# A change to a kernel

A Trainium2 kernel in raw Bass. Each change is traced through the code before it is run; then its result is given, and at the end why.

## The inputs

From the reference program:

~~~python
kernel_name = 'mk_adaln_d1_jaxref_r8_b117b3'
~~~

The reference program's inputs, by name, type and shape:

~~~text
L0_attn_input_states: float32 [4, 512, 512]
L0_attn_in_proj_w: float32 [18560, 512]
L0_attn_conv_w: float32 [10240, 1, 4]
L0_attn_conv_b: float32 [10240]
L0_attn_dt_bias: float32 [128]
L0_attn_A_log: float32 [128]
L0_attn_D: float32 [128]
L0_attn_norm_w: float32 [8192]
L0_attn_out_w: float32 [512, 8192]
L0_ffn_W_base: float32 [512, 512]
L0_ffn_b_base: float32 [512]
L0_ffn_W_router: float32 [8, 512]
L0_ffn_lora_A: float32 [8, 16, 512]
L0_ffn_lora_B: float32 [8, 512, 16]
L0_c: float32 [4, 512]
L0_wmod: float32 [512, 3072]
~~~

## The kernel

This version passes the check below. Parts that the changes do not touch are left out, as marked.

~~~python
from contextlib import ExitStack
import concourse.bass as bass
from concourse import mybir
F32 = mybir.dt.float32
F16 = mybir.dt.float16
BF16 = mybir.dt.bfloat16
U32 = mybir.dt.uint32
ALU = mybir.AluOpType
ACT = mybir.ActivationFunctionType
AX = mybir.AxisListType
P = 128
NB, L, D = 4, 512, 512
KT = D // P
NC = L // P
NTILE = NB * NC
H, HP, NS, NG = 128, 64, 128, 8
HG = H // NG
HH = HG // 2
CH = HH * HP
GC = 2 * CH
XB = GC // P
JB, JC = XB, XB + 1
NA = XB + 2
INTER = H * HP
NE, R = 8, 16
EPS_LN = 1e-5
EPS_RMS = 1e-5
WS = 64.0
SS = 16.0
XS = 16.0
FAR = 1.0e30
ABLK = [[0, 1, 2], [3, 4, 5], [6, 7], [8, 9]]
APOS, GPOS = {}, {}
# ... lines 34 to 42 left out
BPU = _n
GPOS_LAST = {(t, h): 2 * t + h for t in range(NC) for h in range(2)}
TORD = []
# ... lines 46 to 52 left out
TQ = {}
for _q, _it in enumerate(TORD):
    TQ[_it if _it[1] != "x" else ("x", _it[2])] = _q
TPU = len(TORD)
TPRO = NA
TQ_LAST = {(t, k): 3 * t + i for t in range(NC + 1) for i, k in enumerate(("g0", "g1", "s"))}
TQ_LAST[(NC, "g0")], TQ_LAST[(NC, "g1")] = 3 * NC - 1, 3 * NC
WXSLOTS = 3
WXCNT = [len([j for j in range(NA) if j % WXSLOTS == k]) for k in range(WXSLOTS)]
def per_unit(g, k, b, c):
    return g * (NB * k) + (k * b + c)
def build(nc, x_in, wx_in, wg_in, wdt_in, cw_in, cb_in, dtb_in, alog_in, d_in, nw_in, wo_in,
          wb_in, bb_in, wlr_in, lb_in, c_in, wmod_in, out):
    with ExitStack() as ctx:
        def sb(name, shape, dt=F32):
            return ctx.enter_context(nc.sbuf_tensor(name, shape, dt))
        def sem(name):
            return ctx.enter_context(nc.semaphore(name))
        cum_dram = nc.dram_tensor("cum_dram", [NTILE, H, P], F32, kind="Internal").ap()
        cols_dram = nc.dram_tensor("cols_dram", [NTILE, P, NG, 4 * HG], F32, kind="Internal").ap()
        acc_dram = nc.dram_tensor("acc_dram", [NTILE, P, D], F32, kind="Internal").ap()
        gate_dram = nc.dram_tensor("gate_dram", [2, NB, D], F32, kind="Internal").ap()
# ... lines 75 to 85 left out
        BT = sb("BT", [P, L])
        CT = sb("CT", [P, L])
# ... lines 88 to 103 left out
        gT_lo = sb("gT_lo", [P, XB, P], F16)
        contrib = sb("contrib", [P, 2, D])
        sc = sb("sc", [P, P])
        ident = sb("ident", [P, P])
# ... lines 108 to 139 left out
        f_x1, f_x, f_xn = f_slot[0:4] + f_slot[12:14], f_slot[4:6] + f_slot[14:16], f_slot[6:8]
        NX1, NX = len(f_x1), len(f_x)
        f_hT = [v.rearrange("p (k n) -> p k n", k=KT) for v in f_slot[8:10]]
        f_o = f_slot[10:12]
        LR = H + NE
# ... lines 145 to 147 left out
        f_bb = raw[:, 3104:3104 + D]
        f_gab = [z, th]
        f_hw = [sg[:, i * H:(i + 1) * H] for i in range(2)]
        f_hwT = [yin[:, i * P:(i + 1) * P] for i in range(2)]
        banks = [ctx.enter_context(nc.psum_tensor(f"bank{i}", [P, 512], F32)) for i in range(8)]
# ... lines 153 to 169 left out
        wxhi_done, wx_split = sem("wxhi_done"), sem("wx_split")
        raw_ld, wghi_done, wg_split, wohi_done, wo_split = (sem(n) for n in ("raw_loaded", "wghi_done", "wg_split", "wohi_done", "wo_split"))
        nw_ld, nw_ready = sem("nw_loaded"), sem("nw_ready")
        dec_ld = [sem(f"dec_loaded{i}") for i in range(2)]
        cols_ld = [sem(f"cols_loaded{i}") for i in range(2)]
        sel_done, exp_done, s_done = (sem(n) for n in ("sel_done", "exp_done", "s_done"))
        shi_done, slo_done, xhi_done, xlo_done = (sem(n) for n in ("shi_done", "slo_done", "xhi_done", "xlo_done"))
        xdt_done, xw_done, xd_done, ysum_done = (sem(n) for n in ("xdt_done", "xw_done", "xd_done", "ysum_done"))
        inter_done, states_done, intra_done, yin_done = (sem(n) for n in ("inter_done", "states_done", "intra_done", "yin_done"))
        state_scaled, state_ready = sem("state_scaled"), sem("state_ready")
        yall_done, thg_done, gm_done, sq_done = (sem(n) for n in ("yall_done", "thg_done", "gm_done", "sq_done"))
        rs_step, rstd_done, gn_done, ghi_done = (sem(n) for n in ("rs_step", "rstd_done", "gn_done", "ghi_done"))
        pool_passed = sem("pool_passed")
        out_done, out_evac = sem("out_done"), sem("out_evac")
        acc_st = [sem(f"acc_stored{i}") for i in range(2)]
        fw_ld = sem("ffn_weights_loaded")
        f_ld = [sem(f"ffn_tile_loaded{i}") for i in range(NX)]
        fgab_ld = [sem(f"ffn_gates_loaded{i}") for i in range(2)]
        fx_step = sem("fx_step")
        fxm_done, fx1_done, fbn_done, fmv_done, fve_done, flnr_done, fxn_done, fT_done, fh_done = (
            sem(n) for n in ("fxm_done", "fx1_done", "fbn_done", "fmv_done", "fve_done", "flnr_done", "fxn_done", "fT_done", "fh_done"))
        flr_done, fbase_done, frt_step, fexp_done, fhw_done, fhwT_ps, fhwT_done, fo_ps, fo1_done, fom_done, fo_done = (
            sem(n) for n in ("flr_done", "fbase_done", "frt_step", "fexp_done", "fhw_done", "fhwT_ps", "fhwT_done", "fo_ps", "fo1_done", "fom_done", "fo_done"))
        out_st = [sem(f"out_stored{i}") for i in range(2)]
        block = ctx.enter_context(nc.Block())
        def heads(ap, n):
            return ap.unsqueeze(2).to_broadcast([P, HH, n])
        def hview(ap, n):
            return ap.rearrange("p (h n) -> p h n", n=n)
        def col(par, t, arr, h):
            o = arr * HG + h * HH
            return cols[:, par, t, o:o + HH]
        def conv_w(j, k):
            return conv_c[:, j * 4 + k:j * 4 + k + 1]
        def conv_b(j):
            return conv_c[:, NA * 4 + j:NA * 4 + j + 1]
        def tq(last, key):
            return (TQ_LAST if last else TQ)[key]
        def gpos(last, t, h):
            return (GPOS_LAST if last else GPOS)[(t, h)]
        def wx_load(sp, g, j):
            need = (g + 1) * NA + (0 if j < WXSLOTS else j - WXSLOTS + 1)
            if not (isinstance(need, int) and need <= 0):
                sp.wait_ge(wx_split, need)
            sp.dma_start(wx_raw[:, j % WXSLOTS, :], wx_in[g + 1, j]).then_inc(wx_ld[j % WXSLOTS], 16)
        def raw_load(sp, src, q):
            n = KT * GC // 4
            sp.dma_start(raw[:, q * n:(q + 1) * n], src[:, q * n:(q + 1) * n]).then_inc(raw_ld, 16)
        def cols_load(sp, g, b):
            gn, bn_ = (g + 1, 0) if b == NB - 1 else (g, b + 1)
            par = (b + 1) % 2
            tiles = slice(bn_ * NC, (bn_ + 1) * NC)
            sp.dma_start(cols[:, par, :, :], cols_dram[tiles, :, gn, :].rearrange("t p c -> p t c")).then_inc(cols_ld[par], 16)
            sp.dma_start(cdec[:, par, :, :], cols_dram[tiles, P - 1, gn, 2 * HG:3 * HG].partition_broadcast(P)).then_inc(cols_ld[par], 16)
            sp.dma_start(dcol[:, par, :], d_in[gn].partition_broadcast(P)).then_inc(cols_ld[par], 16)
        def dec_load(sp, g, b, t, h):
            t2, b2, g2 = t + 1, b, g
            if t2 == NC:
                t2, b2 = 0, b + 1
            if b2 == NB:
                b2, g2 = 0, g + 1
            src = cum_dram.rearrange("t (g f h) i -> t g f (h i)", g=NG, f=2)[b2 * NC + t2, g2, h, :]
            sp.dma_start(dec[:, h, :], src.partition_broadcast(P)).then_inc(dec_ld[h], 16)
        def sp_group(sp, g, last_group):
            for b in range(NB):
                for t in range(NC):
# ... lines 236 to 255 left out
                    if last_group and (b, t) == (1, 0):
                        sp.wait_ge(wo_split, g * XB + XB)
                        for dst, src in ((f_wb, wb_in), (f_wlr, wlr_in), (f_lb, lb_in), (f_bb, bb_in.partition_broadcast(P))):
                            sp.dma_start(dst, src).then_inc(fw_ld, 16)
                    if (b, t) == (0, 0):
# ... lines 261 to 270 left out
        def _(sp):
# ... lines 272 to 285 left out
            for i, m in enumerate((2, 5)):
                for k in range(KT):
                    with nc.allow_non_contiguous_dma(reason="a column of 4-byte elements, once"):
                        sp.dma_start(gate_dram[i, :, k * P:(k + 1) * P].rearrange("b p -> p b"),
                                     mod_sb[:, m * KT + k, :]).then_inc(gate_st, 16)
            for b in (2, 3):
# ... lines 292 to 297 left out
            for j in range(NA):
                wx_load(sp, -1, j)
            for i in range(NTILE):
                sp.wait_ge(colst_done, i + 1)
                sp.dma_start(cols_dram[i], colst[:, i % 2, :, :]).then_inc(cols_st[i % 2], 16)
            sp.wait_ge(cum_st, 16)
            for i in range(2):
                sp.wait_ge(cols_st[i], 16 * NTILE // 2)
            cols_load(sp, 0, -1)
            for h in range(2):
                dec_load(sp, 0, -1, NC - 1, h)
            with sp.Fori(0, NG - 1) as g:
                sp_group(sp, g, False)
            sp_group(sp, NG - 1, True)
            sp.wait_ge(xd_done, NG * NB * 2 * NC - 2 * NC)
            sp.wait_ge(xc_done, NG * NB * NA)
            sp.wait_ge(gate_st, 16 * 2 * KT)
            for i in range(NTILE + NX):
                if i < NTILE:
                    if i % NC == 0:
                        b = i // NC
                        if b >= 2:
                            sp.wait_ge(fo_done, NC * (b - 1))
                        for m in range(2):
                            sp.dma_start(f_gab[b % 2][:, m, :], gate_dram[m, b].partition_broadcast(P)).then_inc(fgab_ld[b % 2], 16)
                    if i == 2:
                        sp.wait_ge(xd_done, NG * NB * 2 * NC)
                    if i >= NX:
                        sp.wait_ge(fx1_done, i - NX + 1)
                    if i >= NX1:
                        sp.wait_ge(fo_done, i - NX1 + 1)
                    n_step = (NG - 1) * NTILE + i + 1
                    sp.wait_ge(acc_st[n_step % 2], 16 * (n_step // 2 + 2))
                    sp.dma_start(f_x1[i % NX1], acc_dram[i]).then_inc(f_ld[i % NX], 16)
                    sp.dma_start(f_x[i % NX], x_in[i // NC, (i % NC) * P:(i % NC + 1) * P, :]).then_inc(f_ld[i % NX], 16)
                if i >= NX:
                    j = i - NX
                    sp.wait_ge(fo_done, j + 1)
                    sp.dma_start(out[j // NC, (j % NC) * P:(j % NC + 1) * P, :], f_o[j % 2]).then_inc(out_st[j % 2], 16)
            for i in range(2):
                sp.wait_ge(out_st[i], 16 * NTILE // 2)
        @block.tensor
        def _(pe):
            mm, tr = nc.tensor.matmul, nc.tensor.transpose
            def three(out_ap, pairs, n_k):
                for k in range(n_k):
                    ah, al, bh, bl = pairs(k)
                    mm(out_ap, ah, bh, start=(k == 0), stop=False)
                    mm(out_ap, ah, bl, start=False, stop=False)
                    last = mm(out_ap, al, bh, start=False, stop=(k == n_k - 1))
                return last
            def a_block(g, b, j, pos):
                need = per_unit(g, BPU, b, pos - 3 + NA + 1)
                if not (isinstance(need, int) and need <= 0):
                    pe.wait_ge(blk_free, need)
                if b in (-1, NB - 1):
                    pe.wait_ge(wx_split, (g * NA + NA + j + 1) if b == NB - 1 else j + 1)
                s0 = ((b + 1) % NB) * L
                three(proj[pos % 3][:, :], lambda k: (wx_hi[:, j, k, :], wx_lo[:, j, k, :], hT_hi[:, k, s0:s0 + L], hT_lo[:, k, s0:s0 + L]),
                      KT).then_inc(blk_done, 1)
            def x_transposes(g, b, j, local):
                need = per_unit(g, TPU, b, TPRO + local)
                pe.wait_ge(xc_done, per_unit(g, NA, b, NA + j + 1))
                if not (isinstance(need, int) and need <= 0):
                    pe.wait_ge(t_free, need)
                src = BT[:] if j == JB else z[:, j % 2, :]
                for t in range(NC):
                    r = tr(tbank[:, t * P:(t + 1) * P], src[:, t * P:(t + 1) * P], ident[:])
                r.then_inc(t_done, 1)
            def scores(g, b, t, local, last):
                if t == NC:
                    pe.wait_ge(xc_done, per_unit(g, NA, b, 2 * NA))
                    t = 0
                pe.wait_ge(t_free, per_unit(g, TPU, b, TPRO + local))
                mm(tbank[:, 0:P], BT[:, t * P:(t + 1) * P], CT[:, t * P:(t + 1) * P], start=True, stop=True).then_inc(t_done, 1)
            def g_transposes(g, b, t, h, local):
                pe.wait_ge(t_free, per_unit(g, TPU, b, TPRO + local))
                if h == 0:
                    pe.wait_ge(gn_done, per_unit(g, NC, b, t + 1))
                for c in range(NC):
                    r = tr(tbank[:, c * P:(c + 1) * P], g_sb[:, h * CH + c * P:h * CH + (c + 1) * P], ident[:])
                r.then_inc(t_done, 1)
# ... lines 380 to 390 left out
            def inter(g, b, t, h):
                pe.wait_ge(state_ready, per_unit(g, 6, b, 2 * (t - 1) + h + 1))
                if (t, h) != (1, 0):
                    pe.wait_ge(yin_done, per_unit(g, 6, b, 2 * (t - 1) + h))
                mm(ibank[:, :], CT[:, t * P:(t + 1) * P], state[:, h * CH:(h + 1) * CH], start=True, stop=True).then_inc(inter_done, 1)
            def states(g, b, t, h):
                if h == 0 and t == 0:
                    pe.wait_ge(t_free, per_unit(g, TPU, b, TPRO - TPU + TQ[("x", JB)] + 1))
                pe.wait_ge(xw_done, per_unit(g, 6, b, 2 * t + h + 1))
                if (t, h) != (0, 0):
                    pe.wait_ge(state_ready, per_unit(g, 6, b, 2 * t + h))
                mm(sbank[:, :], Btok[:, t, :], xw[:, h, :], start=True, stop=True).then_inc(states_done, 1)
            def intra(g, b, t, h):
                i = per_unit(g, 2 * NC, b, 2 * t + h)
                pe.wait_ge(slo_done, i + 1)
                pe.wait_ge(xlo_done, i + 1)
                if h == 1:
                    pe.wait_ge(yall_done, i)
                for k in range(HH):
                    sl, xl = slice(k * P, (k + 1) * P), slice(k * HP, (k + 1) * HP)
                    r = three(ybank[:, xl], lambda _: (s_hi[:, h, sl], s_lo[:, h, sl], xdt_hi[:, h, xl], xdt_lo[:, h, xl]), 1)
                r.then_inc(intra_done, 1)
            def gate_block(g, b, t, h, last):
                pos = gpos(last, t, h)
                pe.wait_ge(blk_free, per_unit(g, BPU, b, pos - 3 + NA + 1))
                if (b, t) == (0, 0):
                    pe.wait_ge(wg_split, g * 2 + h + 1)
                s0 = b * L + t * P
                three(proj[pos % 3][:, :], lambda k: (hT_hi[:, k, s0:s0 + P], hT_lo[:, k, s0:s0 + P], wg_hi[:, k, h * CH:(h + 1) * CH], wg_lo[:, k, h * CH:(h + 1) * CH]),
                      KT).then_inc(blk_done, 1)
# ... lines 421 to 490 left out
            def group(g, last_group):
                for b in range(NB):
                    for t in range(NC):
                        step(g, b, t, last_group and b == NB - 1)
            with pe.Fori(0, NG - 1) as g:
                group(g, False)
            group(NG - 1, True)
            for h in range(2):
                g_transposes(NG - 1, NB - 1, NC, h, TQ_LAST[(NC, f"g{h}")])
            out_product(NG - 1, NB - 1, NC, True, None)
            def f_transposes(i):
                pe.wait_ge(fxn_done, i + 1)
                if i >= 2:
                    pe.wait_ge(fh_done, KT * (i - 1))
                for k in range(KT):
                    r = tr([tbank, ybank][i % 2][:, k * P:(k + 1) * P], f_xn[i % 2][:, k * P:(k + 1) * P], ident[:])
                r.then_inc(fT_done, 1)
            pe.wait_ge(fw_ld, 64)
            pe.wait_ge(out_evac, NG * NTILE + 1)
            f_transposes(0)
            for i in range(NTILE + 1):
                if i + 1 < NTILE:
                    f_transposes(i + 1)
                if i < NTILE:
                    pe.wait_ge(fh_done, KT * (i + 1))
                    if i >= 2:
                        pe.wait_ge(fhw_done, i - 1)
                    for k in range(KT):
                        r = mm([ibank, sbank][i % 2][:, 0:LR], f_hT[i % 2][:, k, :], f_wlr[:, k, :], start=(k == 0), stop=(k == KT - 1))
                    r.then_inc(flr_done, 1)
                if i >= 1:
                    pe.wait_ge(fhw_done, i)
                    if i >= 2:
                        pe.wait_ge(fhwT_done, i - 1)
                    tr(obank[:, 0:P], f_hw[(i - 1) % 2], ident[:]).then_inc(fhwT_ps, 1)
                if i < NTILE:
                    if i >= 3:
                        pe.wait_ge(fo1_done, i - 2)
                    for k in range(KT):
                        r = mm(proj[i % 3][:, :], f_hT[i % 2][:, k, :], f_wb[:, k, :], start=(k == 0), stop=False)
                    r.then_inc(fbase_done, 1)
                if i >= 1:
                    pe.wait_ge(fhwT_done, i)
                    mm(proj[(i - 1) % 3][:, :], f_hwT[(i - 1) % 2], f_lb, start=False, stop=True).then_inc(fo_ps, 1)
        @block.scalar
        def _(act):
            A = nc.scalar.activation
            def tap0(g, b, j, pos):
                m = per_unit(g, NA, b, NA + j)
                if j >= 2:
                    need = per_unit(g, TPU, b, TPRO + (TPU - TPRO + j - 2 if b < 0 else TQ[("x", j - 2)]) + 1)
                    act.wait_ge(t_done, need)
                elif b >= 0:
# ... lines 544 to 550 left out
            def tanh(g, b, j, pos):
                act.wait_ge(blk_free, per_unit(g, BPU, b, pos + NA + 1))
                A(th[:, j % 2, :], z[:, j % 2, :], ACT.Tanh).then_inc(th_done, 1)
            def x_evac(g, b, j, local):
                act.wait_ge(t_done, per_unit(g, TPU, b, TPRO + local + 1))
                src = tbank[:, :].rearrange("p (t n) -> p t n", t=NC)
                dst = Btok[:] if j == JB else xtok[:, (b + 1) % 2, :, j * P:(j + 1) * P]
                A(dst, src, ACT.Copy).then_inc(t_free, 1)
            def scores_evac(g, b, local):
                act.wait_ge(t_done, per_unit(g, TPU, b, TPRO + local + 1))
                A(sc[:], tbank[:, 0:P], ACT.Copy, scale=SS).then_inc(t_free, 1)
            def gT_head(g, b, t, h, local):
                act.wait_ge(t_done, per_unit(g, TPU, b, TPRO + local + 1))
                A(gT_hi[:, h * NC:(h + 1) * NC, :].rearrange("p c n -> p (c n)"), tbank[:, :], ACT.Copy).then_inc(ghi_done, 1)
            def gate_tanh(g, b, t, h, last):
                pos = gpos(last, t, h)
                if last:
                    prev = 2 * (t - 1) + h if t else GPOS[(NC - 1, h)] - BPU
                else:
                    prev = GPOS[(t - 1, h)] if t else GPOS[(NC - 1, h)] - BPU
                if last or t or b or not isinstance(g, int):
                    act.wait_ge(blk_free, per_unit(g, BPU, b, prev + NA + 1))
                act.wait_ge(blk_done, per_unit(g, BPU, b, pos + NA + 1))
                A(thg[:, h, :], proj[pos % 3][:, :], ACT.Tanh, scale=0.5 / WS).then_inc(thg_done, 1)
            def squares(g, b, t, h):
                i = per_unit(g, 2 * NC, b, 2 * t + h)
                if h == 1:
                    act.wait_ge(sq_done, i)
                act.wait_ge(gm_done, i + 1)
                A(junk, g_sb[:, h * CH:(h + 1) * CH], ACT.Square, accum_out=sumsq[:, h:h + 1]).then_inc(sq_done, 1)
            def decay(g, b, t, h):
                t2, b2 = (t + 1, b) if t < NC - 1 else (0, b + 1)
                act.wait_ge(sel_done, per_unit(g, 2 * NC, b, 2 * t + 2 + h + 1))
                if t2 == 0:
                    act.wait_ge(cols_ld[b2 % 2], 48 * (g * 2 + b2 // 2 + 1))
                minus_cum = col(b2 % 2, t2, 0, h)
                for k in range(HH):
                    r = A(dec[:, h, k * P:(k + 1) * P], dec[:, h, k * P:(k + 1) * P], ACT.Exp, bias=minus_cum[:, k:k + 1], scale=-1.0)
                r.then_inc(exp_done, 1)
            def s_head(g, b, t, h):
                i = per_unit(g, 2 * NC, b, 2 * t + h)
                act.wait_ge(s_done, i + 1)
                if not (isinstance(i, int) and i < 2):
                    act.wait_ge(intra_done, i - 1)
                A(s_hi[:, h, :], dec[:, h, :], ACT.Copy).then_inc(shi_done, 1)
            def x_head(g, b, t, h):
                i = per_unit(g, 2 * NC, b, 2 * t + h)
                act.wait_ge(xdt_done, i + 1)
                if not (isinstance(i, int) and i < 2):
                    act.wait_ge(intra_done, i - 1)
                A(xdt_hi[:, h, :], xdt[:], ACT.Copy).then_inc(xhi_done, 1)
            def weight_heads(g, b, t, last_group):
                if (b, t) == (0, 1):
                    for k in range(XB // 2, XB):
                        wo_head(g, k)
                if not last_group and (b, t) in ((2, 1), (2, 2), (2, 3), (3, 0)):
                    for j in ABLK[(t - 1) % NC]:
                        wx_head(g, j)
                if not last_group and (b, t) == (3, 3):
                    wg_head(g, 0)
            def step(g, b, t, last_group):
# ... lines 612 to 649 left out
                act.wait_ge(out_done, per_unit(g, NC, b, t + 1))
                act.wait_ge(acc_st[t % 2], 16 * per_unit(g, 2, b, t // 2 + 1))
                A(contrib[:, t % 2, :], obank[:, :], ACT.Copy, scale=1.0 / WS).then_inc(out_evac, 1)
                if a and a[1] != JC:
                    x_evac(g, b, a[1], TQ[("x", a[1])])
                if len(a) > 2:
                    tap0(g, b, a[2], APOS[a[2]])
            def wx_head(g, j):
                act.wait_ge(wx_ld[j % WXSLOTS], ((g + 1) * WXCNT[j % WXSLOTS] + j // WXSLOTS + 1) * 16)
                if not (isinstance(g, int) and g < 0):
                    act.wait_ge(blk_done, per_unit(g, BPU, 2, APOS[j] + NA + 1))
                A(wx_hi[:, j, :, :].rearrange("p k n -> p (k n)"), wx_raw[:, j % WXSLOTS, :], ACT.Copy, scale=WS).then_inc(wxhi_done, 1)
            def wg_head(g, h):
                act.wait_ge(raw_ld, g * 128 + 192)
                if not (isinstance(g, int) and g < 0):
                    act.wait_ge(blk_done, per_unit(g, BPU, NB - 1, GPOS[(NC - 1, h)] + NA + 1))
                rv = raw[:].rearrange("p (k n) -> p k n", k=KT)
                A(wg_hi[:, :, h * CH:(h + 1) * CH], rv[:, :, h * CH:(h + 1) * CH], ACT.Copy, scale=WS).then_inc(wghi_done, 1)
            def wo_head(g, k):
                if k == 0:
                    act.wait_ge(raw_ld, g * 128 + 128)
                    act.wait_ge(nw_ready, g + 1)
                A(wo_hi[:, k, :], raw[:, k * D:(k + 1) * D], ACT.Copy, scale=nw64[:, k:k + 1]).then_inc(wohi_done, 1)
            def group(g, last_group):
                for b in range(NB):
                    for t in range(NC):
                        step(g, b, t, last_group)
                        if (b, t) == (0, 0):
                            for k in range(XB // 2):
                                wo_head(g, k)
                if not last_group:
                    wg_head(g, 1)
# ... lines 682 to 728 left out
            group(NG - 1, True)
            for h in range(2):
                gT_head(NG - 1, NB - 1, NC, h, TQ_LAST[(NC, f"g{h}")])
            act.wait_ge(out_done, NG * NTILE + 1)
            act.wait_ge(acc_st[0], 16 * (2 * NG * NB + 1))
            A(contrib[:, 0, :], obank[:, :], ACT.Copy, scale=1.0 / WS).then_inc(out_evac, 1)
            def f_columns(i):
                b = i // NC
                act.wait_ge(fT_done, i + 1)
                if i >= 2:
                    act.wait_ge(fbase_done, i - 1)
                for k in range(KT):
                    A(f_hT[i % 2][:, k, :], [tbank, ybank][i % 2][:, k * P:(k + 1) * P], ACT.Identity,
                      bias=mod_sb[:, 3 * KT + k, b:b + 1], scale=mod_sb[:, 4 * KT + k, b:b + 1]).then_inc(fh_done, 1)
            act.wait_ge(xd_done, NG * NB * 2 * NC)
            f_columns(0)
            for i in range(NTILE + 1):
                if i + 1 < NTILE:
                    f_columns(i + 1)
                if i >= 1:
                    act.wait_ge(fhwT_ps, i)
                    if i >= 3:
                        act.wait_ge(fo_ps, i - 2)
                    A(f_hwT[(i - 1) % 2], obank[:, 0:P], ACT.Copy).then_inc(fhwT_done, 1)
                if i < NTILE:
                    act.wait_ge(frt_step, 13 * i + 2)
                    A(rt[:, 1, :], rt[:, 0, :], ACT.Exp, accum_out=rt[:, 2, 0:1]).then_inc(fexp_done, 1)
        @block.vector
        def _(dve):
            V = nc.vector
            def taps(g, b, j, pos):
                m = per_unit(g, NA, b, NA + j)
                m2 = per_unit(g, 2 * NA, b, 2 * (NA + j))
                dve.wait_ge(tap0_done, m + 1)
                for s in range(1, 4):
                    if s > 1:
                        dve.wait_ge(tap_done, m2 + s - 1)
                    r = V.scalar_tensor_tensor(z[:, j % 2, s:L], proj[pos % 3][:, 0:L - s], conv_w(j, 3 - s), z[:, j % 2, s:L], op0=ALU.mult, op1=ALU.add)
                    r.then_inc(tap_done if s < 3 else blk_free, 1)
            def conv_out(g, b, j):
                dve.wait_ge(th_done, per_unit(g, NA, b, NA + j + 1))
                dst = {JB: BT[:], JC: CT[:]}.get(j, z[:, j % 2, :])
                V.scalar_tensor_tensor(dst, th[:, j % 2, :], 1.0, z[:, j % 2, :], op0=ALU.add, op1=ALU.mult).then_inc(xc_done, 1)
            def gT_rest(g, b, t, h):
                dve.wait_ge(ghi_done, per_unit(g, 2 * NC, b, 2 * t + h + 1))
                V.tensor_tensor(gT_lo[:, h * NC:(h + 1) * NC, :].rearrange("p c n -> p (c n)"), tbank[:, :],
                                gT_hi[:, h * NC:(h + 1) * NC, :].rearrange("p c n -> p (c n)"), ALU.subtract).then_inc(t_free, 1)
            def y_inter(g, b, t, h):
                dve.wait_ge(inter_done, per_unit(g, 6, b, 2 * (t - 1) + h + 1))
                V.tensor_tensor(hview(yin[:], HP), hview(ibank[:, :], HP), heads(col(b % 2, t, 2, h), HP), ALU.mult).then_inc(yin_done, 1)
            def new_state(g, b, t, h):
                dve.wait_ge(states_done, per_unit(g, 6, b, 2 * t + h + 1))
                st = state[:, h * CH:(h + 1) * CH]
                if t == 0:
                    V.tensor_copy(st, sbank[:, :]).then_inc(state_ready, 1)
                else:
                    dve.wait_ge(state_scaled, per_unit(g, 4, b, 2 * (t - 1) + h + 1))
                    V.tensor_tensor(st, st, sbank[:, :], ALU.add).then_inc(state_ready, 1)
            def y_all(g, b, t, h):
                i = per_unit(g, 2 * NC, b, 2 * t + h)
                dve.wait_ge(intra_done, i + 1)
                if t == 0:
                    dve.wait_ge(xd_done, i + 1)
                else:
                    dve.wait_ge(ysum_done, per_unit(g, 6, b, 2 * (t - 1) + h + 1))
                gh = g_sb[:, h * CH:(h + 1) * CH]
                V.scalar_tensor_tensor(gh, ybank[:, :], 1.0 / (SS * XS), gh, op0=ALU.mult, op1=ALU.add).then_inc(yall_done, 1)
            def gate(g, b, t, h, last):
                i = per_unit(g, 2 * NC, b, 2 * t + h)
                pos = gpos(last, t, h)
                dve.wait_ge(thg_done, i + 1)
                if h == 1:
                    dve.wait_ge(gm_done, i)
                    dve.wait_ge(sq_done, i)
                V.scalar_tensor_tensor(sg[:], thg[:, h, :], 1.0, proj[pos % 3][:, :], op0=ALU.add, op1=ALU.mult).then_inc(blk_free, 1)
                dve.wait_ge(yall_done, i + 1)
                dve.wait_ge(blk_free, per_unit(g, BPU, b, pos + NA + 1))
                gh = g_sb[:, h * CH:(h + 1) * CH]
                V.tensor_tensor(gh, gh, sg[:], ALU.mult).then_inc(gm_done, 1)
            def weigh(g, b, t, h, q):
                dve.wait_ge(exp_done, per_unit(g, 2 * NC, b, 2 * t + h + 1))
                dve.wait_ge(t_free, q)
                dv = hview(dec[:, h, :], P)
                V.tensor_tensor(dv, dv, sc[:].unsqueeze(1).to_broadcast([P, HH, P]), ALU.mult).then_inc(s_done, 1)
            def s_rest(g, b, t, h):
                i = per_unit(g, 2 * NC, b, 2 * t + h)
                dve.wait_ge(shi_done, i + 1)
                V.tensor_tensor(s_lo[:, h, :], dec[:, h, :], s_hi[:, h, :], ALU.subtract).then_inc(slo_done, 1)
            def scores_fill(g, b, t, last):
                return per_unit(g, TPU, b, TPRO + tq(last, (t, "s")) + 1)
            def weight_rests(g, b, t, last_group):
                if (b, t) == (0, 1):
                    for k in range(XB // 2, XB):
                        wo_rest(g, k)
                if not last_group and (b, t) in ((2, 1), (2, 2), (2, 3), (3, 0)):
                    for j in ABLK[(t - 1) % NC]:
                        wx_rest(g, j)
                if not last_group and (b, t) == (3, 3):
                    wg_rest(g, 0)
# ... lines 828 to 867 left out
            def conv_consts(g):
                dve.wait_ge(conv_ld, g * 32 + 64)
                V.tensor_scalar(conv_c[:, 0:4 * NA], conv_raw[:, 0:4 * NA], 0.5 / WS, None, ALU.mult).then_inc(conv_ready, 1)
                V.tensor_scalar(conv_c[:, 4 * NA:5 * NA], conv_raw[:, 4 * NA:5 * NA], 0.5, None, ALU.mult).then_inc(conv_ready, 1)
            def wx_rest(g, j):
                dve.wait_ge(wxhi_done, g * NA + NA + j + 1)
                V.scalar_tensor_tensor(wx_lo[:, j, :, :].rearrange("p k n -> p (k n)"), wx_raw[:, j % WXSLOTS, :], WS,
                                       wx_hi[:, j, :, :].rearrange("p k n -> p (k n)"), op0=ALU.mult, op1=ALU.subtract).then_inc(wx_split, 1)
            def wg_rest(g, h):
                dve.wait_ge(wghi_done, g * 2 + 2 + h + 1)
                rv = raw[:].rearrange("p (k n) -> p k n", k=KT)
                V.scalar_tensor_tensor(wg_lo[:, :, h * CH:(h + 1) * CH], rv[:, :, h * CH:(h + 1) * CH], WS,
                                       wg_hi[:, :, h * CH:(h + 1) * CH], op0=ALU.mult, op1=ALU.subtract).then_inc(wg_split, 1)
            def wo_rest(g, k):
                dve.wait_ge(wohi_done, g * XB + k + 1)
                V.scalar_tensor_tensor(wo_lo[:, k, :], raw[:, k * D:(k + 1) * D], nw64[:, k:k + 1], wo_hi[:, k, :], op0=ALU.mult, op1=ALU.subtract).then_inc(wo_split, 1)
            def group(g, last_group):
                dve.wait_ge(nw_ld, g * 16 + 16)
                V.tensor_scalar(nw64[:], nw_raw[:], WS, None, ALU.mult).then_inc(nw_ready, 1)
                for b in range(NB):
                    for t in range(NC):
                        step(g, b, t, last_group)
                        if (b, t) == (0, 0):
                            for k in range(XB // 2):
                                wo_rest(g, k)
                        if (b, t) == (2, NC - 1) and not last_group:
                            conv_consts(g)
                if not last_group:
                    wg_rest(g, 1)
            V.memset(ones[:], 1.0).then_inc(const_ready, 1)
            V.memset(neghalf[:], -0.5).then_inc(const_ready, 1)
            dve.wait_ge(silu_step, 1)
            V.scalar_tensor_tensor(silu_c[:], silu_c[:], 1.0, c_sb[:], op0=ALU.add, op1=ALU.mult).then_inc(silu_step, 1)
            dve.wait_ge(silu_step, 2)
            V.tensor_scalar(silu_c[:], silu_c[:], 0.5, None, ALU.mult).then_inc(silu_step, 1)
            def mchunk(m):
                return mod_sb[:, m * KT:(m + 1) * KT, :]
            dve.wait_ge(modps_done, 6)
            V.tensor_copy(mod_sb[:].rearrange("p a b -> p (a b)"), obank[:, 0:6 * KT * NB]).then_inc(mod_ready, 1)
            dve.wait_ge(mod_ready, 1)
            V.tensor_scalar(mchunk(1), mchunk(1), 1.0, None, ALU.add).then_inc(mod_ready, 1)
            V.tensor_scalar(mchunk(4), mchunk(4), 1.0, None, ALU.add).then_inc(mod_ready, 1)
            n_ready = 3
            for m in (2, 5):
# ... lines 912 to 925 left out
                dve.wait_ge(mod_ready, n_ready)
                V.scalar_tensor_tensor(v, s_v, -1.0, n_v, op0=ALU.add, op1=ALU.mult).then_inc(mod_ready, 1)
                n_ready += 1
            dve.wait_ge(mod_ready, 7)
            V.tensor_copy(small[:, 3:4], neghalf[:, 0:1]).then_inc(mod_ready, 1)
            for b in range(NB):
# ... lines 932 to 941 left out
                dve.wait_ge(mv_done, NC * (b + 1))
                V.tensor_scalar(ve[:], mv[:, :, 1], EPS_LN, None, ALU.add).then_inc(ve_done, 1)
                dve.wait_ge(lnr_done, b + 1)
                for t in range(NC):
# ... lines 946 to 953 left out
            dve.wait_ge(dtp, 3)
            V.tensor_scalar(hm[2], hm[1], 1.0, None, ALU.add).then_inc(dtp, 1)
            dve.wait_ge(dtp, 4)
            V.tensor_scalar(hm[3], hm[2], -1.0, None, ALU.add).then_inc(dtp, 1)
            dve.wait_ge(dtp, 6)
            V.scalar_tensor_tensor(hm[2], hm[3], 0.0, hm[2], op0=ALU.is_equal, op1=ALU.add).then_inc(dtp, 1)
            dve.wait_ge(dtp, 7)
            V.scalar_tensor_tensor(hm[3], hm[3], 0.0, hm[3], op0=ALU.is_equal, op1=ALU.add).then_inc(dtp, 1)
            dve.wait_ge(dtp, 8)
            V.reciprocal(hm[3], hm[3]).then_inc(dtp, 1)
# ... lines 964 to 967 left out
            dve.wait_ge(dtp, 11)
            V.scalar_tensor_tensor(hm[0], hm[0], 0.0, hm[1], op0=ALU.max, op1=ALU.add).then_inc(dtp, 1)
            dve.wait_ge(dtp, 12)
            V.tensor_scalar(hm[1], hm[0], small[:, 2:3], None, ALU.mult).then_inc(dtp, 1)
            dve.wait_ge(dtp, 13)
            for i in range(NTILE - 1):
                V.tensor_tensor_scan(hm[2][:, i * P:(i + 1) * P], ones[:], hm[1][:, i * P:(i + 1) * P], 0.0, ALU.mult, ALU.add).then_inc(dtp, 1)
            i = NTILE - 1
            V.tensor_tensor_scan(hm[2][:, i * P:(i + 1) * P], ones[:], hm[1][:, i * P:(i + 1) * P], 0.0, ALU.mult, ALU.add).then_inc(dt_raw, 1)
            dve.wait_ge(dtp, 28)
            dve.wait_ge(dt_raw, NB + 1)
# ... lines 979 to 1001 left out
            for h in range(2):
                gT_rest(NG - 1, NB - 1, NC, h)
            def f_stats(i):
                dve.wait_ge(fx1_done, i + 1)
                if i:
                    dve.wait_ge(fmv_done, i)
                V.bn_stats(bn[:], f_x1[i % NX1]).then_inc(fbn_done, 1)
                dve.wait_ge(fbn_done, i + 1)
                V.bn_aggr(mv[:, i % 4, :], bn[:]).then_inc(fmv_done, 1)
                dve.wait_ge(fmv_done, i + 1)
                V.tensor_scalar(ve[:, i % 4:i % 4 + 1], mv[:, i % 4, 1:2], EPS_LN, None, ALU.add).then_inc(fve_done, 1)
            def f_norm(i):
                dve.wait_ge(flnr_done, i + 1)
                if i >= 2:
                    dve.wait_ge(fT_done, i - 1)
                V.tensor_scalar(f_xn[i % 2], f_x1[i % NX1], mv[:, i % 4, 0:1], lnr[:, i % 4:i % 4 + 1], ALU.subtract, ALU.mult).then_inc(fxn_done, 1)
            def f_router(i):
                lr = [ibank, sbank][i % 2]
                def router(n_, ins):
                    ins.then_inc(frt_step, 1)
                    dve.wait_ge(frt_step, 13 * i + n_)
                dve.wait_ge(flr_done, i + 1)
                router(1, V.tensor_reduce(rt[:, 2, 1:2], lr[:, H:LR], AX.X, ALU.max))
                router(2, V.tensor_scalar(rt[:, 0, :], lr[:, H:LR], rt[:, 2, 1:2], None, ALU.subtract))
                dve.wait_ge(fexp_done, i + 1)
                router(3, V.reciprocal(rt[:, 3, 0:1], rt[:, 2, 0:1]))
                router(4, V.tensor_scalar(rt[:, 4, :], rt[:, 1, :], rt[:, 3, 0:1], None, ALU.mult))
                router(5, V.max(rt[:, 5, :], rt[:, 4, :]))
                router(6, V.max_index(rt_i[:], rt[:, 5, :], rt[:, 4, :]))
                router(7, V.tensor_copy(rt[:, 6, :], rt_i[:]))
                router(8, V.tensor_tensor(rt[:, 3, 1:2], rt[:, 5, 0:1], rt[:, 5, 1:2], ALU.add))
                router(9, V.reciprocal(rt[:, 3, 2:3], rt[:, 3, 1:2]))
                router(10, V.tensor_scalar(rt[:, 7, 0:2], rt[:, 5, 0:2], rt[:, 3, 2:3], 2.0, ALU.mult, ALU.mult))
                router(11, V.tensor_scalar(rt[:, 8, :], iota8[:], rt[:, 6, 0:1], rt[:, 7, 0:1], ALU.is_equal, ALU.mult))
                router(12, V.tensor_scalar(rt[:, 9, :], iota8[:], rt[:, 6, 1:2], rt[:, 7, 1:2], ALU.is_equal, ALU.mult))
                router(13, V.tensor_tensor(rt[:, 10, :], rt[:, 8, :], rt[:, 9, :], ALU.add))
                if i >= 2:
                    dve.wait_ge(fhwT_ps, i - 1)
                V.tensor_tensor(f_hw[i % 2].rearrange("p (e r) -> p e r", e=NE), lr[:, 0:H].rearrange("p (e r) -> p e r", e=NE),
                                rt[:, 10, :].unsqueeze(2).to_broadcast([P, NE, R]), ALU.mult).then_inc(fhw_done, 1)
            def f_biased(i):
                dve.wait_ge(fo_ps, i + 1)
                if i >= 2:
                    dve.wait_ge(out_st[i % 2], 16 * (i // 2))
                V.tensor_tensor(f_o[i % 2], proj[i % 3][:, :], f_bb, ALU.add).then_inc(fo1_done, 1)
            f_stats(0)
            f_stats(1)
            f_norm(0)
            for i in range(NTILE + 1):
                if i + 1 < NTILE:
                    f_norm(i + 1)
                if i < NTILE:
                    f_router(i)
                if i >= 1:
                    f_biased(i - 1)
                if i + 2 < NTILE:
                    f_stats(i + 2)
        @block.gpsimd
        def _(pool):
            G = nc.gpsimd
            def half(ap, h):
                return hview(ap[:, h * CH:(h + 1) * CH], HP)
            def scale_state(g, b, t, h):
                pool.wait_ge(inter_done, per_unit(g, 6, b, 2 * (t - 1) + h + 1))
                G.tensor_tensor(half(state, h), half(state, h), heads(cdec[:, b % 2, t, h * HH:(h + 1) * HH], HP), ALU.mult).then_inc(state_scaled, 1)
            def x_times_D(g, b, t, h, last):
                pool.wait_ge(t_done, per_unit(g, TPU, b, TPRO + tq(last, (t, f"g{h}")) + 1))
                G.tensor_tensor(half(g_sb, h), half(xtok[:, b % 2, t, :], h), heads(dcol[:, b % 2, h * HH:(h + 1) * HH], HP), ALU.mult).then_inc(xd_done, 1)
            def y_sum(g, b, t, h):
                pool.wait_ge(xd_done, per_unit(g, 2 * NC, b, 2 * t + h + 1))
                pool.wait_ge(yin_done, per_unit(g, 6, b, 2 * (t - 1) + h + 1))
                gh = g_sb[:, h * CH:(h + 1) * CH]
                G.tensor_tensor(gh, gh, yin[:], ALU.add).then_inc(ysum_done, 1)
            def weighted_x(g, b, t, h):
                t2, b2 = (t + 1, b) if t < NC - 1 else (0, b + 1)
# ... lines 1077 to 1088 left out
            def x_rest(g, b, t, h):
                i = per_unit(g, 2 * NC, b, 2 * t + h)
                pool.wait_ge(xhi_done, i + 1)
                G.tensor_tensor(xdt_lo[:, h, :], xdt[:], xdt_hi[:, h, :], ALU.subtract).then_inc(xlo_done, 1)
            def mask(g, b, t, h):
                pool.wait_ge(dec_ld[h], 16 * per_unit(g, NC, b, t + 2))
                pool.sem_inc(pool_passed, 1)
                dv = hview(dec[:, h, :], P)
                G.affine_select(out=dv, in_=dv, compare_op=ALU.is_ge, fill=FAR, base=0, pattern=[[0, HH], [1, P]], channel_multiplier=-1).then_inc(sel_done, 1)
            def rms(g, b, t):
                s = per_unit(g, NC, b, t)
                s2 = per_unit(g, 2 * NC, b, 2 * t)
                pool.wait_ge(sq_done, s2 + 2)
                G.tensor_tensor(rs_tmp[:, 0:1], sumsq[:, 0:1], sumsq[:, 1:2], ALU.add).then_inc(rs_step, 1)
                pool.wait_ge(rs_step, s2 + 1)
                pool.sem_inc(pool_passed, 1)
                G.tensor_scalar(rs_tmp[:, 1:2], rs_tmp[:, 0:1], 1.0 / GC, 4.0 * WS * WS * EPS_RMS, ALU.mult, ALU.add).then_inc(rs_step, 1)
                pool.wait_ge(rs_step, s2 + 2)
                G.tensor_tensor(rstd[:], rs_tmp[:, 1:2], neghalf[:, 0:1], ALU.pow).then_inc(rstd_done, 1)
            def step(g, b, t, last):
# ... lines 1109 to 1124 left out
                i = (b * NC + t - 1) % NTILE
                pool.wait_ge(out_evac, per_unit(g, NC, b, t + 1))
                pool.sem_inc(pool_passed, 1)
                pool.dma_start(acc_dram[i], contrib[:, t % 2, :], accum_op=ALU.add).then_inc(acc_st[t % 2], 16)
            def group(g, last_group):
                for b in range(NB):
                    for t in range(NC):
                        step(g, b, t, last_group and b == NB - 1)
# ... lines 1133 to 1140 left out
            for i in range(2):
                pool.dma_start(acc_dram[8 * i:8 * i + 8].rearrange("t p d -> p t d"),
                               g_sb[:, 0:D].unsqueeze(1).to_broadcast([P, 8, D])).then_inc(acc_st[i], 16)
            for b in range(NB):
                pool.wait_ge(ve_done, b + 1)
                G.tensor_tensor(lnr[:], ve[:], neghalf[:], ALU.pow).then_inc(lnr_done, 1)
            pool.wait_ge(dtp, 13)
            G.tensor_scalar(hm[0], hm[0], XS, None, ALU.mult).then_inc(dt_scaled, 1)
            for i in range(2):
                pool.wait_ge(acc_st[i], 16)
            for h in range(2):
                weighted_x(0, -1, NC - 1, h)
                x_rest(0, 0, 0, h)
            for h in range(2):
                mask(0, -1, NC - 1, h)
            with pool.Fori(0, NG - 1) as g:
                group(g, False)
            group(NG - 1, True)
            pool.wait_ge(out_evac, NG * NTILE + 1)
            pool.dma_start(acc_dram[NTILE - 1], contrib[:, 0, :], accum_op=ALU.add).then_inc(acc_st[0], 16)
            def f_gated(i):
                pool.wait_ge(f_ld[i % NX], 32 * (i // NX + 1))
                pool.wait_ge(fgab_ld[(i // NC) % 2], 32 * (i // (2 * NC) + 1))
                G.tensor_tensor(f_x1[i % NX1], f_x1[i % NX1], f_gab[(i // NC) % 2][:, 0, :], ALU.mult).then_inc(fxm_done, 1)
                pool.wait_ge(fxm_done, i + 1)
                G.tensor_tensor(f_x1[i % NX1], f_x1[i % NX1], f_x[i % NX], ALU.add).then_inc(fx1_done, 1)
            def f_power(i):
                pool.wait_ge(fve_done, i + 1)
                G.tensor_tensor(lnr[:, i % 4:i % 4 + 1], ve[:, i % 4:i % 4 + 1], neghalf[:, 0:1], ALU.pow).then_inc(flnr_done, 1)
            def f_final(i):
                pool.wait_ge(fo1_done, i + 1)
                G.tensor_tensor(f_o[i % 2], f_o[i % 2], f_gab[(i // NC) % 2][:, 1, :], ALU.mult).then_inc(fom_done, 1)
                pool.wait_ge(fom_done, i + 1)
                G.tensor_tensor(f_o[i % 2], f_o[i % 2], f_x1[i % NX1], ALU.add).then_inc(fo_done, 1)
            for i in range(2):
                f_gated(i)
                f_power(i)
            f_gated(2)
            for i in range(NTILE + 1):
                if i + 3 < NTILE:
                    f_gated(i + 3)
                if i >= 1:
                    f_final(i - 1)
                if i + 2 < NTILE:
                    f_power(i + 2)
def kernel(**inputs):
    import numpy as np
    import concourse.bacc as bacc
    from concourse.bass_utils import run_bass_kernel_spmd
    def a(name):
        return np.asarray(inputs[name])
    w_in = a("L0_attn_in_proj_w")
    ns = NG * NS
    gate_w = w_in[:INTER].reshape(NG, GC, KT, P)
    x_w = w_in[INTER:2 * INTER].reshape(NG, XB, P, KT, P)
    b_w = w_in[2 * INTER:2 * INTER + ns].reshape(NG, 1, P, KT, P)
    c_w = w_in[2 * INTER + ns:2 * INTER + 2 * ns].reshape(NG, 1, P, KT, P)
    dt_w = w_in[2 * INTER + 2 * ns:].reshape(H, KT, P)
    def conv_blocks(v):
        n = v.shape[1]
        xs = v[:INTER].reshape(NG, XB, P, n)
        bs = v[INTER:INTER + ns].reshape(NG, 1, P, n)
        cs = v[INTER + ns:].reshape(NG, 1, P, n)
        return np.concatenate([xs, bs, cs], 1).transpose(0, 2, 1, 3).reshape(NG, P, NA * n)
    lora_a = a("L0_ffn_lora_A").reshape(NE * R, KT, P)
    router = a("L0_ffn_W_router").reshape(NE, KT, P)
    arrays = {
        "x": a("L0_attn_input_states"),
        "wx": np.concatenate([x_w, b_w, c_w], 1).transpose(0, 1, 4, 3, 2).reshape(NG, NA, P, KT * P),
        "wg": gate_w.transpose(0, 3, 2, 1).reshape(NG, P, KT * GC),
        "wdt": dt_w.transpose(2, 1, 0).reshape(P, KT * H),
        "cw": conv_blocks(a("L0_attn_conv_w").reshape(-1, 4)),
        "cb": conv_blocks(a("L0_attn_conv_b").reshape(-1, 1)),
        "dtb": a("L0_attn_dt_bias").reshape(H, 1),
        "alog": a("L0_attn_A_log").reshape(H, 1),
        "dsk": a("L0_attn_D").reshape(NG, HG),
        "nw": a("L0_attn_norm_w").reshape(NG, XB, P).transpose(0, 2, 1),
        "wo": a("L0_attn_out_w").reshape(D, NG, XB, P).transpose(1, 3, 2, 0).reshape(NG, P, XB * D),
        "wb": a("L0_ffn_W_base").reshape(D, KT, P).transpose(2, 1, 0),
        "bb": a("L0_ffn_b_base"),
        "wlr": np.concatenate([lora_a, router], 0).transpose(2, 1, 0),
        "lb": a("L0_ffn_lora_B").transpose(0, 2, 1).reshape(NE * R, D),
        "c": a("L0_c").reshape(NB, KT, P).transpose(2, 1, 0).reshape(P, KT * NB),
        "wmod": a("L0_wmod"),
    }
    nc = bacc.Bacc("TRN2", target_bir_lowering=False, num_devices=1)
    sent, aps = {}, []
    for name, v in arrays.items():
        v = np.ascontiguousarray(v)
        sent[f"in_{name}"] = v
        aps.append(nc.dram_tensor(f"in_{name}", v.shape, mybir.dt.from_np(v.dtype), kind="ExternalInput").ap())
    res = nc.dram_tensor("out_0", [NB, L, D], F32, kind="ExternalOutput").ap()
    build(nc, *aps, res)
    r = run_bass_kernel_spmd(nc, [sent], core_ids=[0])
    return r.results[0]["out_0"]
~~~

## The check

Each version is built for the chip and then run in the instruction-level simulator with its race detector on. The run must end, and the outputs must be finite and agree with the reference within bounds. A version can fail by a data race, a semaphore race, a deadlock, NaN or inf, wrong values, a read of memory that it has not written, or a refusal by the build. The simulator fills memory that was never written with NaN and refuses most reads of bytes that still belong to an earlier tile.

## Change 1, to the kernel above

~~~diff
--- before.py
+++ after.py
@@ -509,8 +509,6 @@
             pe.wait_ge(out_evac, NG * NTILE + 1)
             f_transposes(0)
             for i in range(NTILE + 1):
-                if i + 1 < NTILE:
-                    f_transposes(i + 1)
                 if i < NTILE:
                     pe.wait_ge(fh_done, KT * (i + 1))
                     if i >= 2:
@@ -523,6 +521,8 @@
                     if i >= 2:
                         pe.wait_ge(fhwT_done, i - 1)
                     tr(obank[:, 0:P], f_hw[(i - 1) % 2], ident[:]).then_inc(fhwT_ps, 1)
+                if i + 1 < NTILE:
+                    f_transposes(i + 1)
                 if i < NTILE:
                     if i >= 3:
                         pe.wait_ge(fo1_done, i - 2)
@@ -743,13 +743,13 @@
             act.wait_ge(xd_done, NG * NB * 2 * NC)
             f_columns(0)
             for i in range(NTILE + 1):
-                if i + 1 < NTILE:
-                    f_columns(i + 1)
                 if i >= 1:
                     act.wait_ge(fhwT_ps, i)
                     if i >= 3:
                         act.wait_ge(fo_ps, i - 2)
                     A(f_hwT[(i - 1) % 2], obank[:, 0:P], ACT.Copy).then_inc(fhwT_done, 1)
+                if i + 1 < NTILE:
+                    f_columns(i + 1)
                 if i < NTILE:
                     act.wait_ge(frt_step, 13 * i + 2)
                     A(rt[:, 1, :], rt[:, 0, :], ACT.Exp, accum_out=rt[:, 2, 0:1]).then_inc(fexp_done, 1)
@@ -1047,15 +1047,15 @@
             f_stats(0)
             f_stats(1)
             f_norm(0)
-            for i in range(NTILE + 1):
+            for i in range(NTILE + 2):
+                if i + 2 < NTILE:
+                    f_stats(i + 2)
                 if i + 1 < NTILE:
                     f_norm(i + 1)
+                if i >= 2:
+                    f_biased(i - 2)
                 if i < NTILE:
                     f_router(i)
-                if i >= 1:
-                    f_biased(i - 1)
-                if i + 2 < NTILE:
-                    f_stats(i + 2)
         @block.gpsimd
         def _(pool):
             G = nc.gpsimd
@@ -1176,13 +1176,13 @@
                 f_gated(i)
                 f_power(i)
             f_gated(2)
-            for i in range(NTILE + 1):
+            for i in range(NTILE + 2):
+                if i + 2 < NTILE:
+                    f_power(i + 2)
                 if i + 3 < NTILE:
                     f_gated(i + 3)
-                if i >= 1:
-                    f_final(i - 1)
-                if i + 2 < NTILE:
-                    f_power(i + 2)
+                if i >= 2:
+                    f_final(i - 2)
 def kernel(**inputs):
     import numpy as np
     import concourse.bacc as bacc
~~~

### Trace

1. Hunks in order.
 - PE: `f_transposes(i + 1)` moves after the low-rank matmul and the `f_hw` transpose; it touches tbank/ybank, fxn_done, fh_done, fT_done.
 - ACT: `f_columns(i + 1)` moves after the `f_hwT` copy; f_hT, fh_done, fhwT_done, fo_ps.
 - DVE: loop of NTILE + 2 = 18 trips; `f_stats(i + 2)` comes first, then norm(i+1), `f_biased(i - 2)`, router(i). It touches mv, ve, bn, proj, f_o, fo1_done.
 - Pool: 18 trips; `f_power(i + 2)`, `f_gated(i + 3)`, `f_final(i - 2)`. It touches lnr, f_x1, f_x, f_o, fx1_done, fo_done.

2. PE and ACT move. Does the pair still advance? At PE i=0: lr(0) waits fh_done 4, given by the prologue `f_columns(0)`; then f_transposes(1) waits fxn_done 2, from f_norm(1) in DVE trip 0, ahead of router(0). ACT trip 0: f_columns(1) waits fT_done 2, then Exp(0) waits frt_step 2. DVE router(0) waits flr_done 1, already issued before the transposes. No cycle. At i=1: PE lr(1) needs fh_done 8, satisfied by ACT trip 0; tr(0) needs fhw_done 1 from router(0); ACT copies after fhwT_ps 1, then f_columns(2) waits fT_done 3, which PE issues directly after tr(0). This advances.

3. Are the banks guarded? f_transposes(2) overwrites tbank after `pe.wait_ge(fh_done, KT * (i - 1))` = 4, so columns(0) has read it. f_columns(2) overwrites f_hT[0] after fbase_done 1; lr(0) precedes base(0) on PE, and matmuls complete in program order. Those guards still cover the same reads.

4. DVE delay. proj has three banks. Base(3) waits `fo1_done` 1, which is biased(0), now in DVE trip 2. Biased(0) waits fo_ps 1, posted at PE trip 1. Router(2) after it waits flr_done 3, from PE trip 2. PE trip 3 gets its fo1_done from trip 2, so the three banks suffice for the later evacuation.

5. Statistics. f_stats(2) in DVE trip 0 waits fx1_done 3, from the Pool prologue `f_gated(2)`. Pool trip 0 begins with f_power(2), waiting fve_done 3, which that same f_stats(2) supplies. f_stats(4) in trip 2 waits fx1_done 5, from f_gated(4) in Pool trip 1. These close for the first three trips.

6. Pool against f_x1 slots. NX1 = 4 + 2 = 6 and NX = 2 + 2 = 4. Load n waits fo_done n-5. Pool trip i asks for tile i+3, so the slot wait is fo_done i-2, meaning finals through i-3. Final(i-3) is issued in Pool trip i-1. The slot wait alone is satisfied.

7. Does something else stand before that load on SP? SP trip n issues load n, and for n >= 4 also store j = n-4 after `sp.wait_ge(fo_done, j + 1)`. The engine's stream is sequential, so this wait holds load n+1.
 - SP trip 4: load 4 waits fx1_done 1 and is issued (at i=4 the gates for b=1 need no fo_done). Then j=0 waits fo_done 1.
 - SP trip 5: load 5 comes only after that wait.

8. Pool against that, by hand.
 - Prologue: gated(0), gated(1), gated(2).
 - Trip 0: power(2), gated(3); no final.
 - Trip 1: power(3), gated(4); no final. Gated(4) waits f_ld[0] >= 64, from load 4, plus fgab_ld[1] >= 32. Both arrive.
 - Trip 2: power(4) waits fve_done 5 from f_stats(4), which arrives. Then `f_gated(5)` waits `f_ld[1]` >= 32*(5//4+1) = 64. Load 1 gave 32; the other 32 can come only from load 5. `f_final(0)` stands after this wait.

9. Can fo_done reach 1 otherwise? The only increment is the last line of `f_final`. Before the change, Pool trip 1 ran final(0) after gated(4), so SP passed its store wait before Pool trip 2 asked for tile 5. Now SP waits for final(0), final(0) is behind gated(5), and gated(5) waits for load 5, which is behind SP's wait. The cycle is closed on every schedule. DVE then stops in trip 3 at f_stats(5), waiting fx1_done 6.

10. Remaining places. mv and ve have four slots: f_stats(4) reuses slot 0, whose power(0) was awaited by norm(0) through flnr_done 1. `f_biased(2)` with its out_st wait lies beyond the stop. The left-out `step`, `out_product` and the like belong to the earlier groups, and the diff does not alter them.

11. Weighing: steps 2 to 5 show no race in the trips that execute. The certain fault is the SP/Pool cycle at tile 5: fo_done stays at 0 and f_ld[1] at 32. The forecast is a run that never ends.

Verdict before the run: it deadlocks (chance of passing: 2 in 100).

### Result

The version deadlocked.

~~~text
DeadlockException: Deadlock detected!
simulate(): machine quiescent with 5 timeline(s) still parked — deadlock:
  Core 0: PL waits for SP, SP waits for PL.
  The program has branches, so an instruction said to be still to come may never run.
  Core 0: PL is stuck at I-15973 (EventSemaphore, just before kernel.py:1164): ffn_tile_loaded1 (Sem189) is 32 and must be >= 64. SP I-720 (DMACopy, kernel.py:331) would add 16, but comes 2 instructions after I-717, where SP is stuck; 5 more instructions would add to it.
  Core 0: SP is stuck at I-717 (DMACopy, kernel.py:336): fo_done (Sem214) is 0 and must be >= 1. PL I-15980 (TensorTensor, kernel.py:1174) would add 1, but comes 4 instructions after I-15973, where PL is stuck; 15 more instructions would add to it.
  Core 0: PE is stuck at I-7355 (EventSemaphore, just before kernel.py:506): fxn_done (Sem201) is 4 and must be >= 5. DVE I-13683 (TensorScalarPtr, kernel.py:1017) would add 1, but comes 5 instructions after I-13675, where DVE is stuck; 11 more instructions would add to it.
  Core 0: DVE is stuck at I-13675 (EventSemaphore, just before kernel.py:1008): fx1_done (Sem196) is 5 and must be >= 6. PL I-15976 (TensorTensor, kernel.py:1166) would add 1, but comes 2 instructions after I-15973, where PL is stuck; 10 more instructions would add to it.
  Core 0: ACT is stuck at I-10618 (EventSemaphore, just before kernel.py:741): fT_done (Sem202) is 4 and must be >= 5. PE I-7359 (Matmult, kernel.py:506) would add 1, but comes 4 instructions after I-7355, where PE is stuck; 11 more instructions would add to it.
~~~

## Trying a fix

Steps 7 to 9 found this cycle: PL waits for ffn_tile_loaded1 to go from 32 to 64 in `f_gated(5)`, SP for fo_done 1. The repair must supply `f_final(0)` before `f_gated(5)`; swapping them on Pool keeps the extra trip and leaves SP alone.

~~~diff
--- before.py
+++ after.py
@@ -1180,8 +1180,8 @@
                 if i + 2 < NTILE:
                     f_power(i + 2)
+                if i >= 2:
+                    f_final(i - 2)
                 if i + 3 < NTILE:
                     f_gated(i + 3)
-                if i >= 2:
-                    f_final(i - 2)
 def kernel(**inputs):
     import numpy as np
~~~

In Pool trip i, `f_final(i - 2)` needs `f_biased(i - 2)`, which DVE reaches with only tiles up to i + 2 gated. It raises fo_done to i - 1, so SP passes its store and issues load i + 3. The new risk is a cycle through the now earlier fo1_done wait, or a later race the stop hid; the slot guards on f_x1, f_o and proj still count the right tile, so a pass is likely. Chance of passing: 93 in 100.

The patched version passed the check.

The run confirms that the swap on Pool cures the cycle, in the simulator only, as the patched version was not run on a chip. It keeps the extra trip and every moved line except the order of these two calls. On Pool, though, the calls of `f_gated` and `f_final` follow one another as they did before change 1, with `f_final(k)` between `f_gated(k + 4)` and `f_gated(k + 5)`; of that hunk only the earlier `f_power` remains in effect. It gives up starting `f_gated(i + 3)` while `f_final(i - 2)` waits for `fo1_done`. SP's store is another place, so the repair did not have to put `f_final(0)` before `f_gated(5)`, but mending the store alone leaves the gate load's wait at i = 8. No run tested the hunks singly.

## Why change 1 failed

A wait blocks everything after it in its engine's stream; the code and the message show this. Before the change, each `f_final` stood one Pool trip earlier, so the store wait ahead of a load was always met before Pool asked for that tile. The Trainium skill's page "DMA: Bandwidth & Descriptors" says that semaphore waits happen on the issuing sequencer before dispatch, so a chip would hang too.

The trace in hindsight. Steps 7 to 9 decided it, and they hold. The trace did stop short: it checked the gate wait only for b = 1, and its "remaining places" omit the wait for `fo_done` 4 at i = 8. In the failing version `f_gated(8)` stands before `f_final(3)` in Pool trip 5, while load 8 is behind that gate wait, so a second cycle stood behind the first.

The patched version puts `f_final(3)` first there too, so one swap removes both. Its pass also settles that the moved PE, ACT and DVE work, taken together, runs to the last tile without a reported race. No deciding step rested on left-out lines.

To carry over. When a final step is delayed by one trip in a pipeline, recount every wait on its semaphore that stands before a later load in the loading engine's stream, the store waits and the per-batch buffer waits included, as well as the slot wait of the load itself.
